# A change to a kernel

A Trainium2 kernel in raw Bass. Each change is traced through the code before it is run; then its result is given, and at the end why.

## The inputs

From the reference program:

~~~python
kernel_name = 'mk_decoder_postln_d1_seqx_r4_c6f8db'
~~~

The reference program's inputs, by name, type and shape:

~~~text
x: float32 [1, 2048, 256]
ctx_1024: float32 [1, 1601, 256]
L0_attn_Wq: float32 [256, 1024]
L0_attn_Wkv: float32 [256, 2048]
L0_attn_Wout: float32 [1024, 256]
L0_attn_b_out: float32 [256]
L0_attn_pos_emb: float32 [64, 64]
L0_xattn_Wq: float32 [256, 256]
L0_xattn_bq: float32 [256]
L0_xattn_Wk: float32 [256, 256]
L0_xattn_bk: float32 [256]
L0_xattn_Wv: float32 [256, 256]
L0_xattn_bv: float32 [256]
L0_xattn_Wo: float32 [256, 256]
L0_xattn_bo: float32 [256]
L0_ffn_U1: float32 [256, 64]
L0_ffn_V1: float32 [64, 1024]
L0_ffn_b1: float32 [1024]
L0_ffn_U2: float32 [1024, 64]
L0_ffn_V2: float32 [64, 256]
L0_ffn_b2: float32 [256]
~~~

## The kernel

This version passes the check below. Parts that the changes do not touch are left out, as marked.

~~~python
import concourse.bass as bass
from concourse import mybir
from contextlib import ExitStack
F32 = mybir.dt.float32
F32R = mybir.dt.float32r
I16 = mybir.dt.int16
I32 = mybir.dt.int32
ALU = mybir.AluOpType
ACT = mybir.ActivationFunctionType
AX = mybir.AxisListType
N, D = 2048, 256
H, C, T = 16, 64, 64
P = 128
NT = N // P
DC = D // P
BANK = 512
PAIRS = NT // 2
G = H * PAIRS
STEP = N // PAIRS
W = 176
BITS = 8
VW = C + 1
RND2 = 1.5 * 2.0 ** 24
TAIL = N - W
NTAB = N + T
# ... lines 26 to 31 stand in the diff
def wait_apart(eng, sem, value, waited):
    eng.wait_ge(sem, value)
    eng.sem_inc(waited, 1)
def slots_before(g, late):
    if late:
        return SLOTS0 + SLOTS * LASTP + 8 * (g - LASTP)
    return SLOTS0 + SLOTS * g
def attention(nc, A):
    x, Wq, Wkv, pos = A["x"], A["L0_attn_Wq"], A["L0_attn_Wkv"], A["L0_attn_pos_emb"]
    ident, attn, satmin, started, waited = A["ident"], A["attn"], A["satmin"], A["ident_ready"], A["waited"]
    with ExitStack() as ctx:
        def sb(name, shape, dt=F32):
            return ctx.enter_context(nc.sbuf_tensor(name, shape, dt))
        def pb(name, shape, dt=F32):
            return ctx.enter_context(nc.psum_tensor(name, shape, dt))
# ... lines 47 to 53 stand in the diff
        k_hi = sb("k_hi", [P, 2, NTAB], F32R)
        k_lo = sb("k_lo", [P, 2, NTAB], F32R)
        stage = sb("stage", [P, STEP], F32R)
        V = sb("V", [P, 4, NT, VW])
        q_far = sb("q_far", [P, 2 * P], F32R)
        q_now = sb("q_now", [P, 2 * P], F32R)
        probs = sb("probs", [P, 2, N])
        probsT = sb("probsT", [P, 2, NT, P])
        table = sb("table", [P, T])
        tanh = sb("tanh", [P, 2, W])
        twoP = sb("twoP", [P, 2, W])
        cut = sb("cut", [P, 2, W])
        rnd = sb("rnd", [P, 2, W])
        flo = sb("flo", [P, 2, W])
        frac = sb("frac", [P, 2, W])
        dist = sb("dist", [P, 2, W], I16)
        mask = sb("mask", [P, BITS, 2, W], I16)
        z = sb("z", [P, 2, 2, W])
        prod = sb("prod", [P, 2, W])
        corr = sb("corr", [P, 2, W])
        ones = sb("ones", [P, W])
        twos = sb("twos", [P, W])
        ramp = sb("ramp", [P, 2, W])
        posx = cut[:, 0, 0:T]
        rampi = prod[:, :, :].bitcast(I32)
        mx = sb("mx", [P, 2, 4])
        nbias = sb("nbias", [P, 2])
        rsum = sb("rsum", [P, 2])
        Sc = pb("Sc", [P, 4 * BANK])
        near = pb("near", [P, BANK])
        ring = [pb(f"ring{i}", [P, BANK]) for i in range(2)]
        out = pb("out", [P, BANK])
        xs = probs[:, :, :].rearrange("p a (t d) -> p (a t) d", d=D)
        near_win = near[:, 0:2 * (W + T)].rearrange("p (i w) -> p i w", w=W + T)[:, :, 0:W]
        near_E = near[:, 0:2 * (W + T)].rearrange("p (i w) -> p i w", w=W + T)[:, :, W:W + T]
        x_in = sem("x_in")
        pos_in = sem("pos_in")
        w_in = sem("w_in")
        xv_in = sem("xv_in")
        k_moved = sem("k_moved")
        far_in = sem("far_in")
        now_in = sem("now_in")
        consts = sem("consts")
        dve_consts = sem("dve_consts")
        ramped = sem("ramped")
        tabled = sem("tabled")
        slot_full = sem("slot_full")
        slot_out = sem("slot_out")
        hi_done = sem("hi_done")
        lo_done = sem("lo_done")
        near_full = sem("near_full")
        near_out = sem("near_out")
        bank_full = sem("bank_full")
        exp_done = sem("exp_done")
        out_full = sem("out_full")
        dve_unit = sem("dve_unit")
        bias_ready = sem("bias_ready")
        rsum_done = sem("rsum_done")
        out_read = sem("out_read")
        scanned = sem("scanned")
        prod_done = sem("prod_done")
        corr_done = sem("corr_done")
        block = ctx.enter_context(nc.Block())
        UNIT0, UNIT1 = 3, 4
        PAIR_STEPS = UNIT0 + UNIT1
        CHAIN = (["scan 0", "scan 1", "round", "floor 0", "floor 1", "distances", "cut"]
                 + [f"mask {b}" for b in reversed(range(BITS))]
                 + [f"shift {b}" for b in reversed(range(1, BITS))]
                 + ["fractions", "slopes", "last shift"])
# ... lines 123 to 129 stand in the diff
                h, t = g // PAIRS, g % PAIRS
                sp.dma_start(q_far[:, :].bitcast(F32), q2[:, h % 2, bass.ds(t * 2 * P, 2 * P)].bitcast(F32)).then_inc(far_in, 16)
            def load_now(g):
                h, t = g // PAIRS, g % PAIRS
                sp.dma_start(q_now[:, :].bitcast(F32), q2[:, h % 2, bass.ds(t * 2 * P, 2 * P)].bitcast(F32)).then_inc(now_in, 16)
            def weights(h, values=True):
                sp.dma_start(wqk[:, :, 0:C],
                             Wq[:, bass.ds(h * C, C)].rearrange("(c p) n -> p c n", p=P)).then_inc(w_in, 16)
                sp.dma_start(wqk[:, :, C:2 * C],
                             Wkv[:, bass.ds(h * C, C)].rearrange("(c p) n -> p c n", p=P)).then_inc(w_in, 16)
                if values:
# ... lines 141 to 150 stand in the diff
                sp.dma_start(k_hi[0:C, h % 2, at].bitcast(F32), k_hi[C:P, h % 2, at].bitcast(F32)).then_inc(k_moved, 16)
                sp.dma_start(k_lo[0:C, h % 2, at].bitcast(F32), k_lo[C:P, h % 2, at].bitcast(F32)).then_inc(k_moved, 16)
# ... lines 153 to 170 stand in the diff
                    wait_apart(sp, near_full, g + 2, waited)
                    wait_apart(sp, k_moved, G * 48 if late else g * 48 + PAIRS * 48, waited)
                    load_far(g + 2)
                if proj:
                    wait_apart(sp, lo_done, g + (PAIRS + 1), waited)
                    move_k(g + PAIRS)
                if tile:
                    wait_apart(sp, slot_full, base + 6, waited)
                    load_tile(g + 1)
                if now:
                    wait_apart(sp, bank_full, g * 8 + 8, waited)
                    load_now(g + 1)
            with sp.Fori(0, LASTV // PAIRS - 1) as h:
                with sp.Fori(0, PAIRS) as t:
                    body(h * PAIRS + t)
                weights(h + 2)
            with sp.Fori(LASTV - PAIRS, LASTV) as g:
                body(g)
            weights(H - 1, values=False)
            with sp.Fori(LASTV, LASTP) as g:
                body(g, tile=False)
            with sp.Fori(LASTP, G - 2) as g:
                body(g, late=True, proj=False, tile=False)
            body(G - 2, late=True, proj=False, tile=False, far=False)
        @block.gpsimd
        def _(pool):
            nc.gpsimd.memset(V[:, :, :, C:VW], 1.0).then_inc(consts, 1)
            pool.wait_ge(consts, 1)
            nc.gpsimd.iota(rampi[:, :, :], [[0, 2], [-2, W]], base=2 * (W - 1),
                           channel_multiplier=0).then_inc(consts, 1)
            def body(c):
                pool.wait_ge(scanned, c * CH + CH)
                nc.gpsimd.tensor_tensor(prod[:, :, 1:W], frac[:, :, 1:W], z[:, 1, :, 1:W],
                                        ALU.mult).then_inc(prod_done, 1)
            with pool.Fori(0, G) as c:
                body(c)
        @block.scalar
# ... lines 208 to 214 stand in the diff
            def project(s, base, k, values=True):
                h, b = s // PAIRS, (s + 7) % PAIRS
                act.wait_ge(slot_full, base + k + 1)
                at = bass.ds(b * STEP, STEP)
                of_q = nc.scalar.activation(q2[0:C, h % 2, at], ring[k % 2][0:C, 0:STEP], ACT.Copy,
                                            scale=C ** -0.5)
                if not values:
                    of_q.then_inc(slot_out, 2)
                nc.scalar.activation(k_hi[C:P, h % 2, at], ring[k % 2][C:P, 0:STEP], ACT.Copy)\
                    .then_inc(hi_done, 1)
            def first_values(s, base):
                act.wait_ge(slot_full, base + 2)
                nc.scalar.activation(V[:, 0:2, bass.ds(s * 2, 2), 0:C].rearrange("p e t c -> p t e c"),
                                     ring[1][:, 0:4 * C].rearrange("p (t e c) -> p t e c", c=C, e=2),
                                     ACT.Copy).then_inc(slot_out, 2)
            def values(g, base, k):
                act.wait_ge(slot_full, base + k + 2)
                nc.scalar.activation(V[:, bass.ds((g // NT + 1) % 2 * 2, 2), g % NT, 0:C],
                                     ring[(k + 1) % 2][:, 0:2 * C].rearrange("p (e c) -> p e c", c=C),
                                     ACT.Copy).then_inc(slot_out, 2)
            def near_tanh(c):
                act.wait_ge(near_full, c + 1)
                nc.scalar.activation(tanh[:, :, :],
# ... lines 238 to 250 stand in the diff
                    nc.scalar.activation(probsT[:, u, 4 * s:4 * s + 4, :],
                                         ring[(k + s) % 2][:, :].rearrange("p (t q) -> p t q", q=P),
                                         ACT.Copy).then_inc(slot_out, 1)
            def exps(g, u):
                act.wait_ge(bias_ready, g * 2 + u + 1)
                for half in range(2):
                    cols = slice(half * 2 * BANK, (half + 1) * 2 * BANK)
                    nc.scalar.activation(probs[:, u, cols], Sc[:, cols], ACT.Exp,
                                         bias=nbias[:, u:u + 1]).then_inc(exp_done, 1)
            def body(g, late=False, first=False, proj=True, val=True, far=True, near=True):
                base = slots_before(g, late)
                k = 4
                if not first:
                    transposed(1, base, 0)
                if near:
                    act.wait_ge(corr_done, g + 1)
                    near_table(g + 1)
                if proj:
                    project(g + PAIRS, base, k, val)
                exps(g, 0)
                if val:
                    if not first:
                        act.wait_ge(out_full, g * 2)
                    values(g, base, k)
                if proj:
                    k += 2
                transposed(0, base, k)
                if far:
                    act.wait_ge(scanned, g * CH + (CH + 2))
                    near_tanh(g + 2)
                exps(g, 1)
            body(0, first=True)
            with act.Fori(1, LASTV) as g:
                body(g)
            with act.Fori(LASTV, LASTP) as g:
                body(g, val=False)
            with act.Fori(LASTP, G - 2) as g:
                body(g, late=True, proj=False, val=False)
            body(G - 2, late=True, proj=False, val=False, far=False)
            body(G - 1, late=True, proj=False, val=False, far=False, near=False)
            transposed(1, slots_before(G, True), 0)
# ... lines 292 to 326 stand in the diff
                h = c // PAIRS
                pe.wait_ge(far_in, c * 16 + 16)
                for i in range(2):
                    for part, k in enumerate((k_hi, k_lo)):
                        last = nc.tensor.matmul(near[:, i * (W + T):(i + 1) * (W + T)], q_far[:, i * P:(i + 1) * P],
# ... lines 332 to 345 stand in the diff
                for part, k in enumerate((k_hi, k_lo)):
                    last = nc.tensor.matmul(Sc[:, b * BANK:(b + 1) * BANK], q_now[:, u * P:(u + 1) * P],
                                            k[:, h % 2, b * BANK:(b + 1) * BANK],
                                            start=part == 0, stop=part == 1)
                last.then_inc(bank_full, 1)
            def transposes(u, base, k, s):
                pe.wait_ge(slot_out, base + k + s - 1)
                for j in range(4):
                    last = nc.tensor.transpose(ring[(k + s) % 2][:, j * P:(j + 1) * P],
                                               probs[:, u, (4 * s + j) * P:(4 * s + j + 1) * P], ident[:, :])
                last.then_inc(slot_full, 1)
            def outputs(g, u, base, k, wait_read=True, tiles=range(NT)):
                h = g // PAIRS
                if wait_read and tiles[0] == 0:
                    pe.wait_ge(out_read, g * 2 + u)
                for t in tiles:
                    if t % 4 == 0:
                        pe.wait_ge(slot_out, base + k + t // 4 + 1)
                    last = nc.tensor.matmul(out[:, 0:VW], probsT[:, u, t, :], V[:, h % 4, t, :],
                                            start=t == 0, stop=t == NT - 1)
                if tiles[-1] == NT - 1:
                    last.then_inc(out_full, 1)
            def body(g, late=False, first=False, proj=True, val=True, far=True):
                base = slots_before(g, late)
                k = 4
                pe.wait_ge(now_in, g * 16 + 16)
                wait_apart(pe, k_moved, (g // PAIRS) * (PAIRS * 48) + PAIRS * 48, waited)
                if not first:
                    wait_apart(pe, exp_done, g * 4 - 1, waited)
                logits(g, 0, 0)
                logits(g, 0, 1)
                if not first:
                    wait_apart(pe, exp_done, g * 4, waited)
                for n in range(4):
                    if not first:
                        transposes(1, base, 0, n)
                    if n < 2:
                        logits(g, 0, n + 2)
                if not first:
# ... lines 385 to 391 stand in the diff
                wait_apart(pe, exp_done, g * 4 + 1, waited)
                logits(g, 1, 0)
                logits(g, 1, 1)
                wait_apart(pe, exp_done, g * 4 + 2, waited)
                if proj:
                    wait_apart(pe, lo_done, g + (PAIRS + 1), waited)
                for n in range(4):
                    transposes(0, base, k, n)
                    if n < 2:
                        logits(g, 1, n + 2)
                if far:
                    pe.wait_ge(near_out, g * 2 + 4)
                    window(g + 2)
                outputs(g, 0, base, k, wait_read=not first)
            body(0, first=True)
            with pe.Fori(1, LASTV) as g:
                body(g)
            with pe.Fori(LASTV, LASTP) as g:
                body(g, val=False)
            with pe.Fori(LASTP, G - 2) as g:
                body(g, late=True, proj=False, val=False)
            body(G - 2, late=True, proj=False, val=False, far=False)
            body(G - 1, late=True, proj=False, val=False, far=False)
            base = slots_before(G, True)
            pe.wait_ge(exp_done, 4 * G)
            for s in range(4):
                transposes(1, base, 0, s)
            outputs(G - 1, 1, base, 0)
        @block.vector
        def _(dve):
            nc.vector.memset(ones[:, :], 1.0).then_inc(dve_consts, 1)
            nc.vector.memset(twos[:, :], 2.0).then_inc(dve_consts, 1)
            nc.vector.memset(z[:, :, :, :], 0.0).then_inc(dve_consts, 1)
            dve.wait_ge(dve_consts, 3)
            dve.wait_ge(pos_in, 32)
            nc.vector.tensor_scalar(table[:, :], posx[:, ::-1], cut[:, 0, T - 1:T], float(C) ** 0.5,
                                    ALU.subtract, ALU.mult).then_inc(tabled, 1)
            dve.wait_ge(tabled, 1)
            for par in range(2):
                last = nc.vector.tensor_copy(k_hi[:, par, N:NTAB], table[:, :])
            last.then_inc(tabled, 1)
            dve.wait_ge(tabled, 2)
            for par in range(2):
                last = nc.vector.tensor_tensor(k_lo[:, par, N:NTAB], table[:, :], k_hi[:, par, N:NTAB].bitcast(F32),
                                               ALU.subtract)
            last.then_inc(tabled, 1)
# ... lines 438 to 440 left out
            def after(c, step):
                wait_apart(dve, scanned, c * CH + (CHAIN.index(step) + 1), waited)
            def scan_positions(c):
                dve.wait_ge(near_out, c * 2 + 1)
                for i in range(2):
                    nc.vector.tensor_tensor_scan(twoP[:, i, ::-1], tanh[:, i, ::-1], ones[:, :], -1.0,
                                                 ALU.add, ALU.add).then_inc(scanned, 1)
            def round_positions(c):
                after(c, "scan 1")
                nc.vector.tensor_scalar(rnd[:, :, :], twoP[:, :, :], 2.0 * T - 3.0, RND2,
                                        ALU.min, ALU.add).then_inc(scanned, 1)
                nc.vector.tensor_tensor(satmin[:, :], satmin[:, :], twoP[:, :, 0], ALU.min)\
                    .then_inc(ramped, 1)
            def scan_floors(c):
                after(c, "round")
                for i in range(2):
                    nc.vector.tensor_tensor_scan(flo[:, i, ::-1], twos[:, :], rnd[:, i, ::-1], RND2 - 2.0,
                                                 ALU.add, ALU.min).then_inc(scanned, 1)
            def distances(c):
                after(c, "floor 1")
                nc.vector.tensor_tensor(dist[:, :, :], ramp[:, :, :], flo[:, :, :],
                                        ALU.subtract).then_inc(scanned, 1)
            def masks(c):
                after(c, "distances")
                for b in reversed(range(BITS)):
                    nc.vector.tensor_scalar(mask[:, b, :, :], dist[:, :, :], 2 << b, None,
                                            ALU.bitwise_and).then_inc(scanned, 1)
            def shift(c, b):
                after(c, "mask 7" if b == 7 else f"shift {b + 1}")
                if b == 7:
                    wait_apart(dve, near_out, c * 2 + 2, waited)
                k = W - (1 << b)
                nc.vector.copy_predicated(z[:, 0, :, 0:k], mask[:, b, :, 0:k],
                                          z[:, 0, :, 1 << b:W]).then_inc(scanned, 1)
            def clamp(c):
                nc.vector.tensor_scalar(cut[:, :, :], twoP[:, :, :], 2.0 * T - 3.0, 1.0,
                                        ALU.min, ALU.add).then_inc(scanned, 1)
            def fractions(c):
                nc.vector.scalar_tensor_tensor(frac[:, :, :], flo[:, :, :], RND2, cut[:, :, :],
                                               ALU.subtract, ALU.subtract).then_inc(scanned, 1)
            def slopes(c):
                after(c, "shift 1")
                nc.vector.tensor_tensor(z[:, 1, :, 1:W], z[:, 0, :, 0:W - 1], z[:, 0, :, 1:W],
                                        ALU.subtract).then_inc(scanned, 1)
            def last_shift(c):
# ... lines 486 to 490 left out
                last.then_inc(scanned, 1)
# ... lines 492 to 495 left out
            def bank_max(g, u, col, first, last, full):
                dve.wait_ge(bank_full, g * 8 + (u * 4 + full))
                nc.vector.tensor_reduce(mx[:, u, col:col + 1], Sc[:, first * BANK:(last + 1) * BANK], AX.X,
# ... lines 499 to 514 left out
            def scale(g, u):
                h, t = g // PAIRS, g % PAIRS
                dve.wait_ge(rsum_done, g * 2 + u + 1)
                nc.vector.tensor_scalar(attn[:, t * 2 + u, bass.ds(h * C, C)], out[:, 0:C], rsum[:, u:u + 1],
                                        None, ALU.mult).then_inc(out_read, 1)
            def q_rest(s, par):
                h, b = s // PAIRS, (s + 7) % PAIRS
                wait_apart(dve, hi_done, s + 1, waited)
                if not isinstance(s, int) or s > 0:
                    wait_apart(dve, k_moved, s * 48, waited)
                nc.vector.scalar_tensor_tensor(stage[0:C, :], ring[par][0:C, 0:STEP], C ** -0.5,
                                               q2[0:C, h % 2, bass.ds(b * STEP, STEP)].bitcast(F32),
                                               ALU.mult, ALU.subtract)
            def k_rest(s, par):
                h, b = s // PAIRS, (s + 7) % PAIRS
                at = bass.ds(b * STEP, STEP)
                nc.vector.tensor_tensor(k_lo[C:P, h % 2, at], ring[par][C:P, 0:STEP],
                                        k_hi[C:P, h % 2, at].bitcast(F32), ALU.subtract).then_inc(lo_done, 1)
            def body(g, first=False, chain=True, scan=True, proj=True):
                c = g + 1
                bank_max(g, 0, 0, 0, 1, 2)
                add_window(g, 0)
                if chain:
                    scan_floors(c)
                window_max(g, 0, 1, 2, 4)
                bias(g, 0)
                if chain:
                    distances(c)
                    clamp(c)
                    masks(c)
                    shift(c, 7)
                if proj:
                    q_rest(g + PAIRS, 0)
                if chain:
                    shift(c, 6)
                if proj:
                    k_rest(g + PAIRS, 0)
                if chain:
                    shift(c, 5)
                if not first:
                    invert(g - 1, 1)
                bank_max(g, 1, 0, 0, 1, 2)
                if not first:
                    scale(g - 1, 1)
                if chain:
                    shift(c, 4)
                add_window(g, 1)
                if chain:
                    shift(c, 3)
                window_max(g, 1, 1, 3, 3)
                if chain:
                    shift(c, 2)
                bank_max(g, 1, 2, 2, 2, 4)
                bias(g, 1)
                if chain:
                    shift(c, 1)
                    fractions(c)
                    slopes(c)
                    last_shift(c)
                invert(g, 0)
                if scan:
                    scan_positions(c + 1)
                scale(g, 0)
                if scan:
# ... lines 579 to 598 stand in the diff
            corrections(0)
            scan_positions(1)
            round_positions(1)
            body(0, first=True)
            with dve.Fori(1, LASTP) as g:
                body(g)
            with dve.Fori(LASTP, G - 2) as g:
                body(g, proj=False)
            body(G - 2, scan=False, proj=False)
            body(G - 1, chain=False, scan=False, proj=False)
            invert(G - 1, 1)
            scale(G - 1, 1)
def general_attention(nc, A):
    x, Wq, Wkv, pos = A["x"], A["L0_attn_Wq"], A["L0_attn_Wkv"], A["L0_attn_pos_emb"]
    ident, attn, satmin, waited = A["ident"], A["attn"], A["satmin"], A["waited"]
    with ExitStack() as ctx:
        def sb(name, shape, dt=F32):
            return ctx.enter_context(nc.sbuf_tensor("all_" + name, shape, dt))
        def pb(name, shape, dt=F32):
            return ctx.enter_context(nc.psum_tensor("all_" + name, shape, dt))
        def sem(name):
            return ctx.enter_context(nc.semaphore("all_" + name))
        satrow = sb("satrow", [P, 1])
        satone = sb("satone", [1, 1])
        flag = sb("flag", [1, 1], I32)
        xT = sb("xT", [P, DC, N])
        xv = sb("xv", [P, DC, 2 * P])
        wq = sb("wq", [P, DC, C])
        wk = sb("wk", [P, DC, C])
        wv = sb("wv", [P, DC, C])
        qT = sb("qT", [C, N])
        kT = sb("kT", [C, N])
        V = sb("V", [P, NT, VW])
        q_now = sb("q_now", [C, P])
        posx = sb("posx", [C, T])
        table = sb("table", [C, T])
        etab = sb("etab", [P, T])
        slope = sb("slope", [P, T])
        probs = sb("probs", [P, N])
        rem = sb("rem", [P, N])
        piece = sb("piece", [P, N])
        enc = sb("enc", [P, N])
        ones = sb("ones", [P, N])
        probsT = sb("probsT", [P, NT, P])
        nbias = sb("nbias", [P, 1])
        rsum = sb("rsum", [P, 1])
        Sc = pb("Sc", [P, 4 * BANK])
        tab = pb("tab", [P, BANK])
        ring = [pb(f"ring{i}", [P, BANK]) for i in range(2)]
        out = pb("out", [P, BANK])
        xs = probsT[:, :, :].rearrange("p t q -> p (t q)")
# ... lines 650 to 652 left out
        x_in = sem("x_in")
        pos_in = sem("pos_in")
        w_in = sem("w_in")
        xv_in = sem("xv_in")
        consts = sem("consts")
        slot_full = sem("slot_full")
# ... lines 659 to 672 left out
        PROJ = 2 * (N // BANK) + PAIRS
# ... lines 674 to 681 left out
        def _(sp):
            with sp.If(needed(sp) > 0):
                for c in range(2):
                    if c:
                        sp.wait_ge(slot_full, X_SLOTS // 2)
                    sp.dma_start(xs.rearrange("p (t d) -> p t d", d=D),
                                 x[0, c * N // 2:(c + 1) * N // 2, :].rearrange("(t p) d -> p t d", p=P))\
                        .then_inc(x_in, 16)
                sp.dma_start(posx[:, :], pos[:, :]).then_inc(pos_in, 16)
                sp.wait_ge(slot_out, X_SLOTS)
                with sp.Fori(0, H) as h:
                    wait_apart(sp, slot_full, h * HEAD + X_SLOTS, waited)
                    for dst, src, lo in ((wq, Wq, 0), (wk, Wkv, 0), (wv, Wkv, H * C)):
                        sp.dma_start(dst[:, :, :], src[:, bass.ds(h * C + lo, C)]
                                     .rearrange("(c p) n -> p c n", p=P)).then_inc(w_in, 16)
                    for s in range(PAIRS):
                        wait_apart(sp, slot_full, h * HEAD + (X_SLOTS + 2 * (N // BANK) + s), waited)
                        sp.dma_start(xv[:, :, :], xT[:, :, s * 2 * P:(s + 1) * 2 * P]).then_inc(xv_in, 16)
        @block.scalar
        def _(act):
            with act.If(needed(act) > 0):
                def empty(n, par, dst, src, **kw):
                    act.wait_ge(slot_full, n + 1)
                    nc.scalar.activation(dst, src, ACT.Copy, **kw).then_inc(slot_out, 1)
                act.wait_ge(consts, 2)
                for s in range(X_SLOTS):
                    half, c = s // 4, s % 4 // 2
                    at = half * N // 2 + s % 2 * BANK
                    empty(s, s % 2, xT[:, c, at:at + BANK], ring[s % 2][:, :])
                with act.Fori(0, H) as h:
                    base = h * HEAD + X_SLOTS
                    for b in range(N // BANK):
                        empty(base + b, b % 2, qT[:, b * BANK:(b + 1) * BANK], ring[b % 2][0:C, :],
                              scale=C ** -0.5)
                    for b in range(N // BANK):
                        empty(base + (4 + b), b % 2, kT[:, b * BANK:(b + 1) * BANK], ring[b % 2][0:C, :])
                    for s in range(PAIRS):
                        empty(base + (8 + s), s % 2, V[:, 2 * s:2 * s + 2, 0:C],
                              ring[s % 2][:, 0:2 * C].rearrange("p (t c) -> p t c", c=C))
                    with act.Fori(0, NT) as t:
                        u = h * NT + t
                        act.wait_ge(slot_out, h * HEAD + t * 4 + (X_SLOTS + PROJ))
                        nc.scalar.activation(q_now[:, :], qT[:, bass.ds(t * P, P)], ACT.Copy).then_inc(q_ready, 1)
# ... lines 725 to 730 left out
                        for s in range(4):
                            empty(h * HEAD + t * 4 + (X_SLOTS + PROJ + s), s % 2, probsT[:, 4 * s:4 * s + 4, :],
                                  ring[s % 2][:, :].rearrange("p (t q) -> p t q", q=P))
        @block.tensor
        def _(pe):
            pe.wait_ge(sat_done, 1)
            nc.tensor.transpose(out[0:1, 0:P], satrow[:, 0:1], ident[:, :]).then_inc(sat_turned, 1)
            with pe.If(needed(pe) > 0):
                for s in range(X_SLOTS):
                    half, c = s // 4, s % 4 // 2
                    pe.wait_ge(x_in, 16 * half + 16)
                    if s >= 2:
                        pe.wait_ge(slot_out, s - 1)
                    for j in range(4):
                        lo = (s % 2 * 4 + j) * D + c * P
                        last = nc.tensor.transpose(ring[s % 2][:, j * P:(j + 1) * P], xs[:, lo:lo + P], ident[:, :])
                    last.then_inc(slot_full, 1)
                pe.wait_ge(slot_out, X_SLOTS)
                pe.wait_ge(consts, 4)
                with pe.Fori(0, H) as h:
                    base = h * HEAD + X_SLOTS
                    wait_apart(pe, w_in, h * 48 + 48, waited)
                    for n in range(2 * (N // BANK)):
                        b, w = n % 4, (wq, wk)[n // 4]
                        wait_apart(pe, slot_out, base + (n - 1), waited)
                        for c in range(DC):
                            last = nc.tensor.matmul(ring[n % 2][0:C, :], w[:, c, :],
                                                    xT[:, c, b * BANK:(b + 1) * BANK],
                                                    start=c == 0, stop=c == DC - 1)
                        last.then_inc(slot_full, 1)
                    for s in range(PAIRS):
                        wait_apart(pe, slot_out, base + (7 + s), waited)
                        wait_apart(pe, xv_in, (h * PAIRS + (s + 1)) * 16, waited)
                        for i in range(2):
                            for c in range(DC):
                                last = nc.tensor.matmul(ring[s % 2][:, i * C:(i + 1) * C],
                                                        xv[:, c, i * P:(i + 1) * P], wv[:, c, :],
                                                        start=c == 0, stop=c == DC - 1)
                        last.then_inc(slot_full, 1)
                    with pe.Fori(0, NT) as t:
                        u = h * NT + t
                        wait_apart(pe, q_ready, u + 1, waited)
                        for b in range(4):
                            nc.tensor.matmul(Sc[:, b * BANK:(b + 1) * BANK], q_now[:, :],
                                             kT[:, b * BANK:(b + 1) * BANK], start=True, stop=True)
# ... lines 776 to 778 left out
                        for s in range(4):
                            wait_apart(pe, slot_out, h * HEAD + t * 4 + (X_SLOTS + PROJ + s - 1), waited)
                            for j in range(4):
                                lo = (4 * s + j) * P
                                last = nc.tensor.transpose(ring[s % 2][:, j * P:(j + 1) * P], probs[:, lo:lo + P],
                                                           ident[:, :])
                            last.then_inc(slot_full, 1)
# ... lines 786 to 795 left out
        def _(dve):
# ... lines 797 to 801 left out
            with dve.If(needed(dve) > 0):
# ... lines 803 to 810 left out
                with dve.Fori(0, H) as h:
                    with dve.Fori(0, NT) as t:
# ... lines 813 to 828 left out
                        with dve.Fori(0, T - 1) as p:
# ... lines 830 to 833 left out
                            nc.vector.scalar_tensor_tensor(enc[:, :], piece[:, :], slope[:, bass.ds(T - 1 - p, 1)],
# ... lines 835 to 844 left out
                        nc.vector.tensor_scalar(attn[:, t, bass.ds(h * C, C)], out[:, 0:C], rsum[:, 0:1],
                                                None, ALU.mult).then_inc(out_read, 1)
def cross_and_ffn(nc, A, out):
    with ExitStack() as ctx:
        def sb(name, shape, dt=F32):
            return ctx.enter_context(nc.sbuf_tensor(name, shape, dt))
        def pb(name, shape, dt=F32):
            return ctx.enter_context(nc.psum_tensor(name, shape, dt))
        def sem(name):
            return ctx.enter_context(nc.semaphore(name))
        ident, attn, started, waited = A["ident"], A["attn"], A["ident_ready"], A["waited"]
# ... lines 856 to 858 left out
        MB = [(b * BANK, min(BANK, M - b * BANK)) for b in range((M + BANK - 1) // BANK)]
# ... lines 860 to 912 left out
        Sc = pb("Sc2", [P, 4 * BANK])
        ring = [pb(f"ring2{i}", [P, BANK]) for i in range(2)]
        acc = pb("acc", [P, BANK])
        misc = pb("misc", [P, BANK])
# ... lines 917 to 921 left out
        slot_full = sem("slot_full2")
# ... lines 923 to 950 left out
        def stages_of(t):
            if isinstance(t, int):
# ... lines 953 to 956 left out
        def at_iteration(order, t, before):
            n = {s: len([1 for _, q in order if q == s]) for s in "XYZ"}
            if isinstance(t, int) and t <= 0:
# ... lines 960 to 966 left out
        def _(sp):
# ... lines 968 to 985 left out
            def load(t):
                sp.dma_start(at[:, :], attn[:, t, :]).then_inc(at_in, 16)
                sp.dma_start(xin[:, :], A["x"][0, bass.ds(t * P, P), :]).then_inc(xin_in, 16)
            def store(t):
                wait_apart(sp, res_done, t + 1, waited)
                sp.dma_start(out[0, bass.ds(t * P, P), :], res[:, :]).then_inc(stored, 16)
            load(0)
            def reload(t):
                a1 = numbered(ORDER, stages_of(t))["atT1"]
                wait_apart(sp, slot_full, at_iteration(ORDER, t, CTX_SLOTS) + a1 + 1, waited)
# ... lines 996 to 999 left out
            with sp.Fori(1, NT - 2) as t:
# ... lines 1001 to 1007 left out
        def _(pool):
# ... lines 1009 to 1022 left out
            def input_residual(t):
                pool.wait_ge(xin_in, t * 16 + 16)
                if not (isinstance(t, int) and t == 0):
# ... lines 1026 to 1045 left out
            with pool.Fori(1, NT - 1) as t:
# ... lines 1047 to 1054 left out
        def _(act):
            act.wait_ge(const2, 3)
            act.wait_ge(loaded, 18 * 16)
            def empty(n, dst, src, func=ACT.Copy, par=None, **kw):
                act.wait_ge(slot_full, n + 1)
                nc.scalar.activation(dst, src(ring[par]), func, **kw).then_inc(slot_out, 1)
# ... lines 1061 to 1074 left out
            def body(t, stages):
# ... lines 1076 to 1107 left out
                if "X" in stages:
                    act.wait_ge(slot_full, base + s["QT"] + 1)
                    for c in range(DC):
                        last = nc.scalar.activation(QT[:, c, :], ring[s["QT"] % 2][:, c * P:(c + 1) * P],
# ... lines 1112 to 1115 left out
            with act.Fori(1, NT - 1) as t:
# ... lines 1117 to 1120 left out
        def _(pe):
            pe.wait_ge(ctx_in, 32)
            n = 0
            def done(last):
                last.then_inc(slot_full, 1)
            for c in range(DC):
                for b, (lo, w) in enumerate(MB):
                    if n >= 2:
                        pe.wait_ge(slot_out, n - 1)
                    for j in range((w + P - 1) // P):
                        rows = min(P, w - j * P)
                        last = nc.tensor.transpose(ring[n % 2][:, j * P:j * P + rows],
# ... lines 1133 to 1137 left out
            for c in range(DC):
                for lo, w in MB:
                    pe.wait_ge(slot_out, n - 1)
                    for k in range(DC):
                        last = nc.tensor.matmul(ring[n % 2][:, 0:w], Wk2[:, k, c * P:(c + 1) * P],
# ... lines 1143 to 1145 left out
            for lo, m in VSLOTS:
                pe.wait_ge(slot_out, n - 1)
                for j in range(m):
                    rows = MR if lo + j == MT - 1 else P
                    at0 = (lo + j) * P
                    for k in range(DC):
                        last = nc.tensor.matmul(ring[n % 2][0:rows, j * D:(j + 1) * D], cxT[:, k, at0:at0 + rows],
# ... lines 1153 to 1156 left out
            def body(t, stages):
# ... lines 1158 to 1161 left out
                def slot(name):
                    pe.wait_ge(slot_out, base + s[name] - 1)
                    return ring[s[name] % 2]
                def into_misc(name):
                    if isinstance(mbase, int) and mbase + m[name] == 0:
# ... lines 1167 to 1192 left out
                if Y:
                    if not (isinstance(t, int) and t == 0):
# ... lines 1195 to 1246 left out
                if Y:
                    filled("prT3")
                    if not (isinstance(t, int) and t == 0):
# ... lines 1250 to 1280 left out
            with pe.Fori(1, NT - 1) as t:
# ... lines 1282 to 1285 left out
        def _(dve):
# ... lines 1287 to 1297 left out
            def body(t, stages):
# ... lines 1299 to 1317 left out
                if X:
                    dve.wait_ge(xb_done, t + 2)
                    norm(base + s["x1"], base + s["x1"], 0, y1, xb[:, :], x1, x1_done)
                    if not (isinstance(t, int) and t < 0):
# ... lines 1322 to 1329 left out
                if Z:
                    dve.wait_ge(x2b_done, t)
                    norm(base + s["x3"], base + s["x3"], 2, y3, x2b[:, :], res, res_done)
                    if not (isinstance(t, int) and t == 1):
# ... lines 1334 to 1342 left out
            with dve.Fori(2, NT - 1) as t:
# ... lines 1344 to 1349 left out
        def sb(name, shape, dt=F32):
            return ctx.enter_context(nc.sbuf_tensor(name, shape, dt))
# ... lines 1352 to 1354 left out
        A["waited"] = ctx.enter_context(nc.semaphore("waited"))
# ... lines 1356 to 1384 left out
~~~

## The check

Each version is built for the chip and then run in the instruction-level simulator with its race detector on. The run must end, and the outputs must be finite and agree with the reference within bounds. A version can fail by a data race, a semaphore race, a deadlock, NaN or inf, wrong values, a read of memory that it has not written, or a refusal by the build. The simulator fills memory that was never written with NaN and refuses most reads of bytes that still belong to an earlier tile. The race detector takes semaphore waits and drains, with what follows from them, as order. Queue order serves between TensorE's matmuls and transposes, except in the row-tile case below; on another engine it does not order a compute instruction's write after an earlier compute instruction's read, whatever the distance. It also counts as data races, when nothing orders them, two engines on one PSUM bank and 32-partition quadrant, reads included; two matmuls from different row tiles of one tiling mode into one bank and quadrant; and two Pool instructions in which different Q7 cores both read or both write the same 16 partitions, the cores being counted from each operand's start partition. A wait on an engine's compute instruction covers its earlier compute instructions. Most reads of SBUF or PSUM bytes last written under another tensor's name are refused, padding included.

## Change 1, to the kernel above

~~~diff
--- before.py
+++ after.py
@@ -26,6 +26,7 @@
 SATURATED = 2.0 * T - 3.0
 SLOTS0 = 8 + 2 * PAIRS - 4
 SLOTS = 10
+WINDOW0, WINDOW1 = 3, 6
 FIRST = 4
 LASTP = G - PAIRS
 LASTV = G - NT
@@ -47,7 +48,7 @@
         def sem(name):
             return ctx.enter_context(nc.semaphore(name))
         xT = sb("xT", [P, DC, N])
-        xv = sb("xv", [P, DC, 2 * P])
+        xv = sb("xv", [P, DC, P])
         wqk = sb("wqk", [P, DC, 2 * C])
         wv = sb("wv", [P, DC, 2 * C])
         q2 = sb("q2", [P, 2, N], F32R)
@@ -123,7 +124,9 @@
         CH = len(CHAIN)
         @block.sync
         def _(sp):
-            sp.dma_start(xs, x[0].rearrange("(t p) d -> p t d", p=P)).then_inc(x_in, 16)
+            for j in range(NT // 4):
+                sp.dma_start(xs[:, 4 * j:4 * j + 4, :],
+                             x[0, 4 * j * P:4 * (j + 1) * P, :].rearrange("(t p) d -> p t d", p=P)).then_inc(x_in, 16)
             for half in range(2):
                 sp.dma_start(cut[half * C:(half + 1) * C, 0, 0:T], pos[:, :]).then_inc(pos_in, 16)
             def load_far(g):
@@ -141,10 +144,8 @@
                     sp.dma_start(wv[:, :, :],
                                  Wkv[:, bass.ds((h + 1) // 2 * 2 * C + H * C, 2 * C)]
                                  .rearrange("(c p) n -> p c n", p=P)).then_inc(w_in, 16)
-            def load_xv(s):
-                sp.dma_start(xv[:, :, :], xT[:, :, bass.ds((s % PAIRS) * 2 * P, 2 * P)]).then_inc(xv_in, 16)
             def load_tile(g):
-                sp.dma_start(xv[:, :, 0:P], xT[:, :, bass.ds((g % NT) * P, P)]).then_inc(xv_in, 16)
+                sp.dma_start(xv[:, :, :], xT[:, :, bass.ds((g % NT) * P, P)]).then_inc(xv_in, 16)
             def move_k(s):
                 h, b = s // PAIRS, (s + 7) % PAIRS
                 at = bass.ds(b * STEP, STEP)
@@ -153,18 +154,20 @@
                 sp.dma_start(q2[C:P, h % 2, at].bitcast(F32), stage[0:C, :].bitcast(F32)).then_inc(k_moved, 16)
             weights(0)
             sp.wait_ge(slot_out, 8)
-            load_xv(0)
-            with sp.Fori(0, PAIRS) as s:
-                wait_apart(sp, lo_done, s + 1, waited)
+            load_tile(0)
+            for s in range(PAIRS):
+                sp.wait_ge(lo_done, s + 1)
                 move_k(s)
-                wait_apart(sp, slot_full, s * 2 + 10, waited)
-                load_xv(s + 1)
+                if s == 1:
+                    sp.wait_ge(k_moved, 2 * 48)
+                    load_far(0)
+                    load_now(0)
+                if s == 4:
+                    sp.wait_ge(k_moved, 5 * 48)
+                    sp.wait_ge(near_full, 1)
+                    load_far(1)
+            sp.wait_ge(slot_full, 8 + 2 * PAIRS)
             weights(1)
-            sp.wait_ge(k_moved, PAIRS * 48)
-            load_far(0)
-            load_now(0)
-            sp.wait_ge(near_full, 1)
-            load_far(1)
             def body(g, late=False, proj=True, tile=True, far=True, now=True):
                 base = slots_before(g, late)
                 if far:
@@ -208,7 +211,7 @@
         def _(act):
             for s in range(8):
                 act.wait_ge(slot_full, s + 1)
-                nc.scalar.activation(xT[:, s // 4, (s % 4) * BANK:(s % 4 + 1) * BANK], ring[s % 2][:, :],
+                nc.scalar.activation(xT[:, s % 2, s // 2 * BANK:(s // 2 + 1) * BANK], ring[s % 2][:, :],
                                      ACT.Copy).then_inc(slot_out, 1)
             act.wait_ge(consts, 1)
             act.wait_ge(dve_consts, 3)
@@ -238,13 +241,15 @@
                                      near_win, ACT.Tanh, scale=0.5).then_inc(near_out, 1)
             def near_table(c):
                 nc.scalar.activation(z[:, 0, :, W - T:W], near_E, ACT.Copy).then_inc(near_out, 1)
-            with act.Fori(0, PAIRS) as s:
+            for s in range(PAIRS):
                 project(s, 8 + s * 2, 0)
                 first_values(s, 8 + s * 2)
-            near_tanh(0)
-            near_table(0)
-            act.wait_ge(scanned, 2)
-            near_tanh(1)
+                if s == WINDOW0:
+                    near_tanh(0)
+                    near_table(0)
+                if s == WINDOW1:
+                    act.wait_ge(scanned, 2)
+                    near_tanh(1)
             def transposed(u, base, k):
                 for s in range(4):
                     act.wait_ge(slot_full, base + k + s + 1)
@@ -292,35 +297,38 @@
         @block.tensor
         def _(pe):
             pe.wait_ge(started, 2)
-            pe.wait_ge(x_in, 16)
             for s in range(8):
+                pe.wait_ge(x_in, s // 2 * 16 + 16)
                 if s >= 2:
                     pe.wait_ge(slot_out, s - 1)
                 for j in range(4):
                     last = nc.tensor.transpose(ring[s % 2][:, j * P:(j + 1) * P],
-                                               xs[:, (s % 4) * 4 + j, (s // 4) * P:(s // 4 + 1) * P],
+                                               xs[:, s // 2 * 4 + j, s % 2 * P:(s % 2 + 1) * P],
                                                ident[:, :])
                 last.then_inc(slot_full, 1)
-            def project(s, base, k, weights_at, tiles):
+            def project(s, base, k, weights_at, val=True):
+                ahead = isinstance(s, int) and s < PAIRS
                 b = (s + 7) % PAIRS
                 pe.wait_ge(w_in, weights_at)
-                if k == 0 and not isinstance(s, int):
-                    wait_apart(pe, lo_done, s, waited)
+                if ahead and s > 0:
+                    pe.wait_ge(lo_done, s)
                 pe.wait_ge(slot_out, base + k - 1)
                 for c in range(DC):
                     last = nc.tensor.matmul(ring[k % 2][:, 0:STEP], wqk[:, c, :],
                                             xT[:, c, bass.ds(b * STEP, STEP)],
                                             start=c == 0, stop=c == DC - 1)
-                if not tiles:
+                if not val:
                     last.then_inc(slot_full, 2)
                     return
                 last.then_inc(slot_full, 1)
-                pe.wait_ge(xv_in, s * 16 + 16)
+                if not ahead:
+                    pe.wait_ge(xv_in, (s - PAIRS) * 16 + 16)
                 pe.wait_ge(slot_out, base + k)
-                for i in range(tiles):
+                for i in range(2 if ahead else 1):
                     for c in range(DC):
+                        tile = xT[:, c, (2 * s + i) * P:(2 * s + i + 1) * P] if ahead else xv[:, c, :]
                         last = nc.tensor.matmul(ring[(k + 1) % 2][:, i * 2 * C:(i + 1) * 2 * C],
-                                                xv[:, c, i * P:(i + 1) * P], wv[:, c, :],
+                                                tile, wv[:, c, :],
                                                 start=c == 0, stop=c == DC - 1)
                 last.then_inc(slot_full, 1)
             def window(c):
@@ -332,14 +340,14 @@
                                                 k[:, h % 2, TAIL:NTAB], start=part == 0, stop=part == 1)
                 last.then_inc(near_full, 1)
             pe.wait_ge(slot_out, 8)
-            project(0, 8, 0, 48, 2)
-            with pe.Fori(1, PAIRS) as s:
-                project(s, 8 + s * 2, 0, 48, 2)
-            pe.wait_ge(tabled, 3)
-            pe.wait_ge(k_moved, PAIRS * 48)
-            window(0)
-            pe.wait_ge(near_out, 2)
-            window(1)
+            for s in range(PAIRS):
+                project(s, 8 + s * 2, 0, 48)
+                if s == WINDOW0:
+                    pe.wait_ge(tabled, 3)
+                    window(0)
+                if s == WINDOW1:
+                    pe.wait_ge(near_out, 2)
+                    window(1)
             BANKS = [0, 1, 3, 2]
             def logits(g, u, n):
                 h, b = g // PAIRS, BANKS[n]
@@ -385,7 +393,7 @@
                     outputs(g - 1, 1, base, 0, tiles=range(FIRST))
                 if proj:
                     weights_at = (g // PAIRS) * 48 + 96 if val else H * 48 - 16
-                    project(g + PAIRS, base, k, weights_at, 1 if val else 0)
+                    project(g + PAIRS, base, k, weights_at, val)
                     k += 2
                 if not first:
                     outputs(g - 1, 1, base, 0, tiles=range(FIRST, NT))
@@ -579,20 +587,27 @@
                     round_positions(c + 1)
                 if chain:
                     corrections(c)
-            q_rest(0, 0)
-            k_rest(0, 0)
-            with dve.Fori(1, PAIRS) as s:
+            def first_rests(s):
                 q_rest(s, 0)
                 k_rest(s, 0)
             dve.wait_ge(ramped, 2)
+            for s in range(WINDOW0 + 1):
+                first_rests(s)
             scan_positions(0)
             round_positions(0)
             scan_floors(0)
+            first_rests(4)
             distances(0)
             clamp(0)
             masks(0)
-            for b in (7, 6, 5, 4, 3, 2, 1):
+            first_rests(5)
+            for b in (7, 6, 5):
                 shift(0, b)
+            first_rests(6)
+            for b in (4, 3, 2):
+                shift(0, b)
+            first_rests(7)
+            shift(0, 1)
             fractions(0)
             slopes(0)
             last_shift(0)
~~~

### Trace

1. The diff, in order.
   - Constants: `WINDOW0, WINDOW1 = 3, 6`.
   - `xv` shrinks to `[P, DC, P]`.
   - The x load becomes four DMAs into `xs` (a view of `probs`), each adding 16 to `x_in`.
   - `load_xv` goes; `load_tile` fills all of `xv`.
   - SP prologue: one `load_tile(0)`, an unrolled `move_k` loop, with `load_far(0)`, `load_now(0)` at s=1 and `load_far(1)` at s=4, then `weights(1)`.
   - ACT: the `xT` copy index is reordered; the first windows move inside the projection loop.
   - PE: `x_in` waits per slot pair, transposes reordered, `project` takes `val` and reads `xT` directly for s<8, windows follow s=3 and s=6.
   - DVE: `first_rests(s)` is interleaved with chain 0.

2. Transpose order. PE slot s reads `xs[:, s // 2 * 4 + j, s % 2 * P:...]`, so s=0 gives row tiles 0-3, chunk 0; s=3 gives tiles 4-7, chunk 1; s=7 gives tiles 12-15, chunk 1. ACT writes `xT[:, s % 2, s // 2 * BANK:...]`, so s=3 lands in chunk 1, columns 512-1023. The two agree, and the eight slots cover both chunks of 2048 columns.

3. The x load. SP issues, with nothing between them, four DMAs: j=0 fills tiles 0-3, up to j=3 for tiles 12-15, all with `.then_inc(x_in, 16)`. PE runs `pe.wait_ge(x_in, s // 2 * 16 + 16)`: 16 for s=0,1, 32 for s=2,3, 48 for s=4,5 and 64 for s=6,7. Can the value 16 be met by anything but DMA 0? No wait holds DMA 1 back until DMA 0 lands, so all four may be in flight together. The Trainium skill, on why a DMA adds 16, says that the sixteen engines finish independently, each adding one, and that two DMAs in flight on one semaphore let a threshold fill from the later DMA's early completions. One interleaving: DMA 0 has 12 increments, DMA 1 has 4, the sum is 16, and PE transposes tiles 0-3 while part of them has not arrived. Thresholds 32 and 48 have the same fault; only 64 equals the full total. The old wait was 16 on a single DMA, which was complete. The wait at 16 is therefore open to different increments.

4. Is there another order for those loads? PE waits `started` before the loop, which concerns the identity; no printed line ties it to `x_in`. Nothing on SP separates the four. Issuing from one queue does not keep their increments on `x_in` apart either: the skill's DMA page states that completion is not FIFO per issuing engine. The fault stays.

5. A comparison of shared counters inside this file. `w_in` is waited at 48 after three loads; `pos_in` at 32 after two; `k_moved` at multiples of 48, with each later group held by `lo_done`; `general_attention` holds its second x load by `sp.wait_ge(slot_full, X_SLOTS // 2)`. Each of those reaches a total before a further increment can start; `x_in` in the new prologue does not.

6. The new `k_moved` waits. At s=1 SP has issued `move_k(0)` and `move_k(1)`, six DMAs, 96 = 2*48, and no later one. At s=4 the total is 240 = 5*48. DVE's `wait_apart(dve, k_moved, s * 48, waited)` sits in `q_rest(s)`, before `lo_done` s+1, which gates `move_k(s)`. No foreign increment can meet these waits.

7. Data for the early windows. TAIL = 2048-176 = 1872. s=0 gives b=7, columns 1792-2047, so `window(0)` needs only block 7 plus the table. `load_far(0)` and `load_now(0)` read q2 columns 0-255, b=0, made at s=1. `load_far(1)` reads columns 256-511, b=1, made at s=2. SP's `k_moved` waits of 96 and 240 cover both. PE drops its own `k_moved` wait, but `far_in` 16 follows SP's wait at 96, and `tabled` 3 remains. The reads are covered.

8. Could the interleaving deadlock? PE after s=3 needs `far_in` 16, from SP at s=1 after `lo_done` 2. ACT after s=3 needs `near_full` 1. DVE does rests 0-3, then `scan_positions(0)` needs `near_out` 1. SP at s=4 needs `lo_done` 5; DVE reaches `first_rests(4)` after the floor scans, with `hi_done` 5 from ACT's s=4. PE's `window(1)` after s=6 needs `near_out` 2 and `far_in` 32; ACT after s=6 needs `scanned` 2 and `near_full` 2. DVE's `first_rests(7)` needs `hi_done` 8, which follows. `shift(0,7)` needs `near_out` 2, already given. No cycle appears.

9. The near buffers. `near_tanh(1)` overwrites `tanh` only after `scanned` 2, both scans of chain 0. `window(1)` overwrites `near` after `near_out` 2, both ACT reads. `scan_positions(1)` waits `near_out` 3, which is `near_tanh(1)`. The numbering 1, 2, 3 is kept.

10. Values projection. For s=0..7 `project` reads tiles 2s and 2s+1 from `xT`, so s=7 reads tiles 14 and 15; these were complete after `pe.wait_ge(slot_out, 8)`. With g=0, s=8 is an int, `ahead` is False, and the `xv_in` wait is 16, matching `load_tile(0)`; g=1 waits 32, after `load_tile(1)`, which waits `slot_full` at base+6. Operand shapes `[P, P]` match `xv[:, c, :]`. `weights(1)` waits `slot_full` 24, the end of s=7's values, so `wqk` and `wv` are free.

11. Ring reuse. `project(s)` for s=1..7 waits `lo_done` s before rewriting `ring[0]`, and `slot_out` base-1 covers ACT's reads. For s=8, `lo_done` 8 is passed on by the body's earlier waits: `now_in` does not carry it, but `k_moved` 384 does, since `move_k(7)` follows `lo_done` 8.

12. Weighing. The rest of the reordering holds up under the counts. The `x_in` waits at 16, 32 and 48 can each be met by increments of different unordered DMAs, and this comes at the kernel's first transposes, ahead of every other changed access. A partial landing would also be a data race on `xs`, but the ambiguous wait is its cause. The forecast is a semaphore race; the remaining doubt is whether the checker counts same-queue DMAs as ordered.

Verdict before the run: it fails with a semaphore race (chance of passing: 15 in 100).

### Result

The version failed with a semaphore race.

~~~text
SemaphoreRace: PE (I-992) waits for semaphore $102 x_in >= 16, which can be met by SP (I-72) (incremented it to 16) and also by SP (I-75) (incremented it to 64): on hardware the wait may pass after either.
~~~

## Trying a fix

Step 3 found this fault: `x_in >= 16` on PE (I-992) can be met by SP's first load (I-72, to 16) or last (I-75, to 64). Waits 32 and 48 share it. Each load needs its own semaphore, which keeps the four-piece overlap; no other printed counter has the slip.

~~~diff
--- before.py
+++ after.py
@@ -88,5 +88,5 @@
         near_win = near[:, 0:2 * (W + T)].rearrange("p (i w) -> p i w", w=W + T)[:, :, 0:W]
         near_E = near[:, 0:2 * (W + T)].rearrange("p (i w) -> p i w", w=W + T)[:, :, W:W + T]
-        x_in = sem("x_in")
+        x_in = [sem(f"x_in{j}") for j in range(NT // 4)]
         pos_in = sem("pos_in")
         w_in = sem("w_in")
@@ -127,5 +127,5 @@
             for j in range(NT // 4):
                 sp.dma_start(xs[:, 4 * j:4 * j + 4, :],
-                             x[0, 4 * j * P:4 * (j + 1) * P, :].rearrange("(t p) d -> p t d", p=P)).then_inc(x_in, 16)
+                             x[0, 4 * j * P:4 * (j + 1) * P, :].rearrange("(t p) d -> p t d", p=P)).then_inc(x_in[j], 16)
             for half in range(2):
                 sp.dma_start(cut[half * C:(half + 1) * C, 0, 0:T], pos[:, :]).then_inc(pos_in, 16)
@@ -299,5 +299,5 @@
             pe.wait_ge(started, 2)
             for s in range(8):
-                pe.wait_ge(x_in, s // 2 * 16 + 16)
+                pe.wait_ge(x_in[s // 2], 16)
                 if s >= 2:
                     pe.wait_ge(slot_out, s - 1)
~~~

Each `x_in[j]` receives one increment of 16 from one load, so PE's wait before slots 2j and 2j+1 has a single source and proves that row tiles 4j to 4j+3 landed. Three more semaphores are allocated. The remaining risk is a fault in the interleaved windows that stopped at x_in hid; recounting `far_in`, `near_out`, `k_moved` and `lo_done` shows neither a race nor a cycle. Chance of passing: 86 in 100.

The patched version passed the check.

The pass confirms that one semaphore per load removes the race and that no hidden fault follows in the simulator; the patched version was not run on a chip. The patch cures the fault, since each wait of 16 is the full total of a single load. It adds no order between loads and gives up only three further semaphores; the four loads may still overlap. The printed code shows no other place to mend.

## Why change 1 failed

The rule is in the Trainium skill's DMA page: completion is not FIFO per issuing engine, so of loads in flight together, one that is waited on by itself needs a semaphore that the others do not raise; those that share one are proven landed by it only at their full sum. The page reports stale data seen on trn2 from such sharing, so on a chip PE could transpose tiles of `xs` before they arrive. Before the change a single DMA fed `x_in`, and 16 was its full count.

The trace in hindsight. Step 3 decided it. The counts recompute: 2*48 = 96, 5*48 = 240, 8*48 = 384, `slot_full` 8 + 16 = 24, `xv_in` 16 then 32, TAIL 1872. Step 12 left open whether the checker takes DMAs of one queue as ordered; the message settles that it does not for these loads' increments of `x_in`. The deadlock, ring and window checks of steps 6 to 11 are consistent with the patched version, which keeps that code and passes. Step 4 holds too: nothing on SP separates the four loads, and completion is not FIFO per issuing engine, so their increments on `x_in` can mix.

To carry over. When one DMA load is split into several in flight at once, check whether their shared semaphore is waited on at a partial total: on that semaphore, only a wait for the sum of all of them proves that any one has landed.
